# A change to a kernel

A Trainium2 kernel in raw Bass. Each change is traced through the code before it is run; then its result is given, and at the end why.

## The inputs

From the reference program:

~~~python
kernel_name = 'mk_gnn_preln_d4_gnn_r32_3cae65'
~~~

The reference program's inputs, by name, type and shape:

~~~text
x: float32 [3125, 128]
src: int32 [50000]
dst: int32 [50000]
edge_attr_64: float32 [50000, 64]
edge_weight: float32 [50000]
L0_gnn_fc_w: float32 [128, 128]
L0_gnn_fc_b: float32 [128]
L0_gnn_conv_w: float32 [2, 128, 128]
L0_gnn_conv_b: float32 [2, 128]
L0_gnn_bn_gamma: float32 [3, 128]
L0_gnn_bn_beta: float32 [3, 128]
L1_gnn_W_node: float32 [128, 128]
L1_gnn_W_edge: float32 [128, 64]
L1_gnn_a: float32 [4, 96]
L2_gnn_Wq: float32 [128, 128]
L2_gnn_bq: float32 [128]
L2_gnn_Wk: float32 [128, 128]
L2_gnn_bk: float32 [128]
L2_gnn_Wv: float32 [128, 128]
L2_gnn_bv: float32 [128]
L2_gnn_Wo: float32 [128, 128]
L2_gnn_bo: float32 [128]
L3_gnn_Wt: float32 [2, 128, 128]
L3_gnn_bt: float32 [2, 128]
L3_gnn_Wg: float32 [2, 128]
L3_gnn_bg: float32 [2]
~~~

## The kernel

This version passes the check below. Parts that the changes do not touch are left out, as marked.

~~~python
import concourse.bass as bass
from concourse import mybir
from contextlib import ExitStack
F32 = mybir.dt.float32
BF16 = mybir.dt.bfloat16
I32 = mybir.dt.int32
U32 = mybir.dt.uint32
ALU = mybir.AluOpType
ACT = mybir.ActivationFunctionType
AX = mybir.AxisListType.X
P = 128
D = 128
N = 3125
E = 50000
NB = (N + P - 1) // P
NP = NB * P
TAIL = N - (NB - 1) * P
LANES = 125
COLS = E // LANES
TILES = (E // P + NB + 15) // 16 * 16
G = 8
PAIRS = TILES // (2 * G)
GROUPS = TILES // G
SLOTS = 2 * G + 1
RING = 4
ITERS = GROUPS // RING
REC = 8
R_SRC, R_DST, R_W, R_E = 0, 1, 2, 4
# ... lines 29 to 36 left out
DEEP = 8
# ... lines 38 to 40 left out
    return sum(GROUPS for q in PASSES[:k] if q in kinds)
# ... lines 42 to 75 left out
def there(g, before=GROUPS):
    return not isinstance(g, int) or 0 <= g < before
def gnn_kernel(nc, x, src, dst, edge_attr, edge_weight, fc_w, fc_b, conv_w, conv_b, bn_gamma, bn_beta,
               W_node, W_edge, a_vec, Wq, bq, Wk, bk, Wv, bv, Wo, bo, Wt, bt, Wg, bg, out):
    ctx = ExitStack()
    with ctx:
        def sb(name, shape, dt=F32):
            return ctx.enter_context(nc.sbuf_tensor(name, shape, dt))
        def sem(name):
            return ctx.enter_context(nc.semaphore(name))
# ... lines 86 to 92 left out
        ident = sb("ident", [P, P])
        tri = sb("tri", [P, P])
        ones = sb("ones", [P, P])
        X = sb("X", [P, NB, D])
        HN = sb("HN", [P, NB, D])
        pool2 = sb("pool2", [P, 13104])
        rows = pool2[:, 0:RING * G * D].rearrange("p (a t f) -> p a t f", a=RING, t=G)
        OH = pool2[:, RING * G * D:2 * RING * G * D].rearrange("p (a t n) -> p a t n", a=RING, t=G)
        FT = pool2[:, 13104 - NP:13104]
        arena = sb("arena", [P, 3 * NB * D + NB * 8 + 2 * TILES * H])
        big = arena[:, 0:3 * NB * D + NB * 8]
        ZT = big[:, 0:NP]
        HT = big[:, NP:2 * NP]
        TAB = big[:, 2 * NP:2 * NP + NB * AW].rearrange("p (b f) -> p b f", b=NB)
        QKV = big[:, 0:3 * NP].rearrange("p (b f) -> p b f", b=NB)
        ACC = sb("ACC", [P, NB * AW])
        acc3 = ACC[:, :].rearrange("p (b f) -> p b f", b=NB)
        M = sb("M", [P, NB * H])
        m3 = M[:, :].rearrange("p (b h) -> p b h", b=NB)
        stat = sb("stat", [P, 8, NB])
        lnst = M[:, 0:NB * 6].rearrange("p (b s) -> p b s", s=6)
        meanvar = stat[:, 0:2, :].rearrange("p a b -> p (a b)").rearrange("p (b s) -> p b s", s=2)
# ... lines 115 to 117 left out
        dinv_in = sb("dinv_in", [P, NB])
        dinv_out = sb("dinv_out", [P, NB])
# ... lines 120 to 126 left out
        wT = sb("wT", [P, 8, D])
        wfc = sb("wfc", [P, 3, D])
        ust = sb("ust", [P, 8])
        wedge = sb("wedge", [P, 2, 64])
        abd = sb("abd", [P, 12])
# ... lines 132 to 137 stand in the diff
        recU = S[:, :].rearrange("p (t r) -> p t r", r=REC)
        key = sb("key", [P, TILES])
        blk_i = sb("blk_i", [P, TILES], I32)
        MT = arena[:, 3 * NB * D + NB * 8 + TILES * H:3 * NB * D + NB * 8 + 2 * TILES * H]
        rec_all = MT[:, 0:COLS * REC].rearrange("p (c r) -> p c r", r=REC)
        rec = rec_all[0:LANES, :, :]
        e_dst = FT[0:LANES, 0:COLS].bitcast(I32)
        e_src = FT[0:LANES, COLS:2 * COLS].bitcast(I32)
# ... lines 146 to 160 left out
        idx_s = tblk[:, :].bitcast(U32)
        idx_u = ZT[:, NP - TILES:NP].bitcast(U32)
        hn1 = HN[:, :, :].rearrange("p b f -> p (b f)")
        ea = hn1[0:LANES, 0:2048].rearrange("p (a f) -> p a f", a=2)
        eaT = hn1[:, 2048:2048 + 8 * LANES].rearrange("p (a f) -> p a f", a=2)
        wide = {k: arena[:, 0:DEEP * G * WIDTH[k]].rearrange("p (a t f) -> p a t f", a=DEEP, t=G) for k in HEADS}
        iota_i = rows[:, 0, 0:4, :].rearrange("p a f -> p (a f)").bitcast(I32)
# ... lines 168 to 174 stand in the diff
        tlast_i = sb("tlast_i", [P, NB], I32)
        OHF = pool2[:, 0:2 * G * P].rearrange("p (a t n) -> p a t n", a=2, n=P)
        OHT = pool2[:, 2 * G * P:4 * G * P].rearrange("p (a t n) -> p a t n", a=2, n=P)
        dstb = pool2[:, 4 * G * P:6 * G * P].bitcast(BF16).rearrange("p (a t n) -> p a t n", a=4, n=P)
        WG0 = 6 * G * P
        SB0 = WG0 + 2 * G * WW[3]
        weighed = {k: pool2[:, WG0:WG0 + 2 * G * WW[k]].rearrange("p (a t f) -> p a t f", a=2, t=G) for k in HEADS}
# ... lines 182 to 190 left out
        last = sb("last", [P, TILES])
# ... lines 192 to 210 left out
        bank = [ctx.enter_context(nc.psum_tensor(f"bank{i}", [P, 512], F32)) for i in range(8)]
# ... lines 212 to 242 left out
        s_sorted = sem("s_sorted")
        s_sign = sem("s_sign")
        s_recs = sem("s_recs")
        s_wt = sem("s_wt")
# ... lines 247 to 252 stand in the diff
        s_zt = sem("s_zt")
        s_side = sem("s_side")
        s_side_read = sem("s_side_read")
        s_gate_in = sem("s_gate_in")
        s_gate_out = sem("s_gate_out")
        s_back = sem("s_back")
        s_taken = sem("s_taken")
# ... lines 260 to 266 stand in the diff
        s_table = sem("s_table")
        s_stored = [sem(f"s_stored{k}") for k in range(len(PASSES))]
        s_idx = sem("s_idx")
        s_gate = sem("s_gate")
        s_rows = [sem(f"s_rows{i}") for i in range(RING)]
# ... lines 272 to 315 left out
        s_dve = sem("s_dve")
# ... lines 317 to 320 left out
        def records(k):
            return recU if k == 0 else recS
        def bcast(ap, shape):
            return ap.to_broadcast(shape)
        iota_p = bank[3][:, 0:P]
        iota2_p = bank[3][:, P:2 * P]
        ident_p = bank[3][:, 2 * P:3 * P]
# ... lines 328 to 334 stand in the diff
        def flow(*lanes):
            for slot in range(CHUNKS + max(lag for lag, _ in lanes)):
                for lag, work in lanes:
                    if 0 <= slot - lag < CHUNKS:
                        work(*T_CH[slot - lag])
        def before(stage, c, table):
            return CHUNKS * table[stage] + c
        @block.sync
        def _(sp):
# ... lines 344 to 356 left out
            sp.dma_start(X[:, 0:NB - 1, :], x[0:(NB - 1) * P, :].rearrange("(b p) f -> p b f", p=P)).then_inc(s_load_x, 16)
            sp.dma_start(X[0:TAIL, NB - 1, :], x[(NB - 1) * P:N, :]).then_inc(s_load_x, 16)
            sp.wait_ge(s_recdef, 1)
            sp.dma_start(rec_rows, recS[:, :, :].rearrange("p t r -> p (t r)")).then_inc(s_recinit, 16)
# ... lines 361 to 365 left out
            def store(to, of, landed, c, n):
                if n == 4:
                    sp.dma_start(to[c * 4 * P:(c + 1) * 4 * P, :].rearrange("(b p) f -> p b f", p=P), of[:, 4 * c:4 * c + 4, :]).then_inc(landed, 16)
                else:
                    sp.dma_start(to[c * 4 * P:N, :], of[0:TAIL, 4 * c, :]).then_inc(landed, 16)
# ... lines 371 to 398 left out
        def _(pool):
# ... lines 400 to 412 left out
            for k in range(len(PASSES)):
                pool.wait_ge(s_stored[k], 16 * CHUNKS)
                pool.wait_ge(s_idx, 1 if k == 0 else 2)
                idx = idx_u if k == 0 else idx_s
                for g in range(GROUPS):
                    if k in HEADS:
                        to, landed = wide[k][:, g % DEEP], s_wide[g % DEEP]
                        if g >= DEEP:
                            pool.wait_ge(s_msg, groups_before(k, ("part",)) + g - DEEP + 1)
                    else:
                        to, landed = rows[:, g % RING], s_rows[g % RING]
                        if k or g >= RING:
                            pool.wait_ge(s_part, groups_before(k, ("sum",)) + g - RING + 1)
# ... lines 426 to 430 left out
        def _(act):
# ... lines 432 to 434 left out
            for k, w in enumerate([fc_w, conv_w[0], conv_w[1]]):
                act.dma_start(wfc[:, k, :], w).then_inc(s_load_w, 16)
            for k, v in enumerate([fc_b, conv_b[0], conv_b[1], bn_gamma[0], bn_gamma[1], bn_gamma[2],
                                   bn_beta[0], bn_beta[1], bn_beta[2]]):
                act.dma_start(cols[:, k:k + 1], v.rearrange("(p o) -> p o", o=1)).then_inc(s_load_w, 16)
            for k, v in enumerate([bo, bt[0], bt[1], Wg[0], Wg[1]]):
                act.dma_start(cols[:, 9 + k:10 + k], v.rearrange("(p o) -> p o", o=1)).then_inc(s_load_w, 16)
            for k, v in enumerate([bq, bk, bv]):
                act.dma_start(bqkv[:, k, :], v.rearrange("(o f) -> o f", o=1).broadcast_to([P, D])).then_inc(s_load_w, 16)
            act.dma_start(bgb[:, :], bg.rearrange("(o f) -> o f", o=1).broadcast_to([P, 2])).then_inc(s_load_w, 16)
            def link(ins):
# ... lines 446 to 464 stand in the diff
                    g = before(stage, c, MADE)
                    act.wait_ge(s_made, g + 1)
                    to, of = ZT[:, c * 512:c * 512 + n * P], bank[4 + g % 2][:, 0:n * P]
                    if bias is None:
                        nc.scalar.activation(to, of, ACT.Copy).then_inc(s_zt, 1)
                    else:
                        nc.scalar.activation(to, of, ACT.Identity, bias=bias).then_inc(s_zt, 1)
                return work
            def gates(stage):
                def work(c, n):
                    g = before(stage, c, SIDE)
                    act.wait_ge(s_side, g + 1)
                    nc.scalar.activation(stat[:, 6, 4 * c:4 * c + n], bank[2 + g % 2][:, 0:n], ACT.Tanh,
                                         bias=bgb[:, stage - 6:stage - 5]).then_inc(s_side_read, 1)
                return work
            def only(chunk, work):
                return lambda c, n: work() if c == chunk else None
# ... lines 482 to 485 left out
            act.sem_inc(s_ue, 1)
            act.wait_ge(s_recbase, 1)
            def edge_scores(g, half):
                act.wait_ge(s_es, g + 1)
                act.sem_inc(s_gate, 1)
                nc.scalar.activation(rec[:, bass.ds(G * g, G), R_E:R_E + 4],
                                     bank[2 + half][0:LANES, 0:32].rearrange("p (c h) -> p c h", h=4), ACT.Copy).then_inc(s_esc, 1)
            for i, buf, loads in edge_loads(act):
                for half in range(2):
# ... lines 495 to 500 left out
                    nc.scalar.activation(eaT[:, half, :], bank[half][:, 0:4 * LANES], ACT.Copy).then_inc(s_eaTc, 1)
# ... lines 502 to 504 left out
            def sort_records():
# ... lines 506 to 510 left out
                for i in steps(act, PAIRS):
                    for half in range(2):
# ... lines 513 to 518 left out
                        for j in range(G):
                            nc.scalar.activation(signs[:, half, j, :], bank[j // 4][:, (j % 4) * P:(j % 4 + 1) * P], ACT.Sign,
                                                 scale=-1.0, bias=key[:, bass.ds(G * g + j, 1)],
# ... lines 522 to 532 left out
            def root():
                answer(stat[:, 3, :], stat[:, 2, :], ACT.Sqrt)
            def part_pass(k):
# ... lines 536 to 539 left out
                def transposed(g, half, slot, loads):
# ... lines 541 to 545 left out
                    nc.scalar.activation(o, dstb[:, slot, :, :].rearrange("p t n -> p (t n)"), ACT.Square,
                                         scale=-1.0, bias=lane[:, 0:1]).then_inc(s_sq, 1)
# ... lines 548 to 558 left out
                def onehots(g, half):
# ... lines 560 to 562 left out
                    for j in range(G):
                        one = recS[:, bass.ds(G * g + j, 1), :].rearrange("p t r -> p (t r)")
                        nc.scalar.activation(OHF[:, half, j, :], iota[:, 0:P], ACT.Square, scale=-1.0,
                                             bias=one[:, R_DST:R_DST + 1]).then_inc(s_osq, 1)
# ... lines 567 to 569 left out
                def exponents(p):
# ... lines 571 to 576 left out
                    for half in range(2):
# ... lines 578 to 580 left out
                        to = weighed[k][:, half, :, :]
# ... lines 582 to 585 left out
                def leave(p, which, half):
# ... lines 587 to 589 left out
                    act.sem_inc(s_gate, 1)
                    for c in range(3):
                        n = min(3, G - 3 * c)
                        nc.scalar.activation(sums[k][:, which, G * half + 3 * c:G * half + 3 * c + n, :],
                                             bank[c][:, 0:n * WW[k]].rearrange("p (t f) -> p t f", t=n), ACT.Copy).then_inc(s_sums, 1)
                def factors(p, which):
# ... lines 596 to 598 left out
                    act.sem_inc(s_gate, 1)
                    nc.scalar.activation(bank[6][:, 0:SLOTS * heads], factor[:, which, 0:SLOTS * heads], ACT.Exp).then_inc(s_factor, 1)
# ... lines 601 to 622 left out
                        onehots(2 * p - 2, 0)
            for c, n in enumerate([4, 3]):
                act.wait_ge(s_wt, c + 1)
                nc.scalar.activation(wT[:, 4 * c:4 * c + n, :].rearrange("p b f -> p (b f)"), bank[c][:, 0:n * P], ACT.Copy).then_inc(s_wtc, 1)
            root(); root()
# ... lines 628 to 636 stand in the diff
                    to = HT if layer == 0 else FT
# ... lines 638 to 664 stand in the diff
                        last = nc.tensor.transpose(bank[g % 2][:, q * P:(q + 1) * P], HN[:, 4 * c + q, :], ident[:, :])
                    last.then_inc(s_turned, 1)
                return work
# ... lines 668 to 674 stand in the diff
                return work
            def side(stage, of, column, width):
# ... lines 677 to 683 stand in the diff
                        pe.wait_ge(s_side_read, g - 1)
                    for q in range(n):
                        last = nc.tensor.matmul(bank[2 + g % 2][:, q * width:(q + 1) * width], of[:, (4 * c + q) * P:(4 * c + q + 1) * P], column,
                                                start=True, stop=True)
                    last.then_inc(s_side, 1)
                return work
            def back(stage):
                def work(c, n):
                    g = before(stage, c, MADE)
                    if stage == 0:
                        pe.wait_ge(s_relu, c + 1)
                    elif stage < 3:
                        pe.wait_ge(s_hadd, CHUNKS * (stage - 1) + c + 1)
                    else:
                        pe.wait_ge(s_zt, g + 1)
                    if g >= 2:
                        pe.wait_ge(s_taken, g - 1)
                    of = HT if stage < 3 else ZT
                    for q in range(n):
# ... lines 703 to 710 stand in the diff
                        pe.wait_ge(s_kv, b - 3)
                    nc.tensor.matmul(bank[4 + b % 4][:, 0:3 * D], FT[:, b * P:(b + 1) * P], wT[:, 1:4, :].rearrange("p a f -> p (a f)"),
                                     start=True, stop=True).then_inc(s_qkv, 1)
            def prefixes():
# ... lines 715 to 721 left out
            def edge_transposes(g, half, buf):
                if there(g - 2):
                    pe.wait_ge(s_eaTc, g - 1)
                for j in range(4):
                    last = nc.tensor.transpose(bank[half][:, j * LANES:(j + 1) * LANES],
                                               ea[:, buf, half * 512 + j * P:half * 512 + (j + 1) * P], ident[0:LANES, 0:LANES])
                last.then_inc(s_eaT, 1)
            def edge_products(g, half):
# ... lines 730 to 732 left out
                for j in range(4):
                    last = nc.tensor.matmul(bank[2 + half][0:LANES, 8 * j:8 * j + 8],
                                            eaT[:, half, j * LANES:(j + 1) * LANES], ue2[:, :], start=True, stop=True)
                last.then_inc(s_es, 1)
# ... lines 737 to 746 left out
            for i in rounds(pe, COLS // G // 2):
                for both in range(2):
                    for kind in range(2):
                        pe.wait_ge(s_hoh, 4 * i + 2 * both + kind + 1)
                        buf = 2 * both + kind
                        for j in range(G):
                            first = isinstance(i, int) and i == 0 and both == 0 and j == 0
                            final = isinstance(i, int) and i > 0 and both == 1 and j == G - 1
                            last = nc.tensor.matmul(bank[6 - 2 * kind][:, 64:64 + NB], ohlo[:, buf * 1024 + j * P:buf * 1024 + (j + 1) * P],
                                                    ohhi[:, buf, j, :], start=first, stop=final)
                        last.then_inc(s_hmm, 1)
            def sort_keys(g, half):
# ... lines 759 to 761 left out
                for q in range(2):
                    nc.tensor.matmul(bank[q][:, :], onesb[:, :], lane_diag[:, :, :].rearrange("p t n -> p (t n)"),
                                     start=True, stop=False)
                    last = nc.tensor.matmul(bank[q][:, :], c128b[:, :],
                                            dgb[:, half, 4 * q:4 * q + 4, :].rearrange("p t n -> p (t n)"), start=False, stop=True)
                last.then_inc(s_keyb, 1)
            def sort_products(g, half):
# ... lines 769 to 771 left out
                for j in range(G):
                    for part in range(3):
                        last = nc.tensor.matmul(bank[2][:, REC * j:REC * (j + 1)], permb[:, half, j, :],
                                                rec3[part][:, bass.ds(REC * (G * g + j), REC)], start=(part == 0), stop=(part == 2))
                last.then_inc(s_sorted, 1)
# ... lines 777 to 781 left out
            def edge_tables():
# ... lines 783 to 786 left out
                nc.tensor.matmul(bank[1][0:P - 1, 0:TILES], ident[:, 1:P], dcol, start=True, stop=True).then_inc(s_dT, 1)
# ... lines 788 to 797 left out
            def sum_pass(k):
                own = groups_before(k, ("sum",))
                parts = groups_before(k, ("sum",))
                ones_of = G if k < 2 else 1
                ones_before = G * own if k < 2 else 2 * G * GROUPS + own - 2 * GROUPS
                if k == 1:
                    edge_tables()
                for i in steps(pe, ITERS):
                    for q in range(RING):
                        g = RING * i + q
                        pe.wait_ge(s_ohw, ones_before + ones_of * (g + 1))
                        if parts or there(g - 2):
# ... lines 810 to 817 stand in the diff
                            if there(g - 1):
                                sort_products(g - 1, 1 - q % 2)
                if k == 0:
                    sort_products(GROUPS - 1, 1)
            def part_pass(k):
# ... lines 823 to 841 left out
                def turn_scores(p, sl):
# ... lines 843 to 845 left out
                    nc.tensor.transpose(bank[3][:, 0:P], sg16[:, sl, :, :].rearrange("p t h -> p (t h)"), ident[:, :]).then_inc(s_runT, 1)
                def turn_maxima(p):
                    pe.wait_ge(s_full, p0 + p + 1)
                    nc.tensor.transpose(bank[3][:, P:2 * P], full[:, :], ident[:, :]).then_inc(s_runTT, 1)
# ... lines 850 to 877 left out
            for c, n in enumerate([4, 3]):
                for q in range(n):
                    last = nc.tensor.transpose(bank[c][:, q * P:(q + 1) * P], wraw[:, 4 * c + q, :], ident[:, :])
                last.then_inc(s_wt, 1)
# ... lines 882 to 889 stand in the diff
            pe.wait_ge(s_feat, 1)
            part_pass(2)
            flow((0, turn(4)), (1, products))
            pe.wait_ge(s_q, NB)
# ... lines 894 to 903 stand in the diff
            asked = [0]
            v = nc.vector
            def link(ins):
                done[0] += 1
                ins.then_inc(s_dve, 1)
                dve.wait_ge(s_dve, done[0])
# ... lines 910 to 912 left out
            def ask():
                dve.sem_inc(s_sq_in, 1)
# ... lines 915 to 917 left out
            dve.sem_inc(s_abd0, 1)
# ... lines 919 to 931 left out
            dve.sem_inc(s_consts, 1)
            link(v.memset(recS[:, :, :], 0.0))
            link(v.memset(recS[:, :, R_DST], float(P)))
            dve.sem_inc(s_recdef, 1)
# ... lines 936 to 939 left out
            dve.sem_inc(s_recbase, 1)
# ... lines 941 to 988 left out
            with dve.Fori(0, NB, 1) as b:
                v.scalar_tensor_tensor(tblk[:, :], iota[:, 0:TILES], tcount[:, 1, bass.ds(b, 1)], tblk[:, :],
                                       ALU.is_ge, ALU.add).then_inc(s_masked, 1)
# ... lines 992 to 1007 left out
            for i in rounds(dve, COLS // G // 2):
                for both in range(2):
                    g = 2 * i + both
                    for kind, (blk, loc) in enumerate(((e_blk[:, :], rec[:, :, R_DST]), (e_sblk[:, :], e_sloc[:, :]))):
# ... lines 1012 to 1014 left out
                        v.tensor_tensor(ohlo[:, buf * 1024:(buf + 1) * 1024].rearrange("p (g n) -> p g n", g=G),
                                        counting.unsqueeze(1).to_broadcast([LANES, G, P]),
                                        loc[:, bass.ds(G * g, G)].unsqueeze(2).to_broadcast([LANES, G, P]), ALU.is_equal).then_inc(s_rank, 1)
                        v.tensor_tensor(ohhi[:, buf, :, :], counting[:, 0:NB].unsqueeze(1).to_broadcast([LANES, G, NB]),
                                        blk[:, bass.ds(G * g, G)].unsqueeze(2).to_broadcast([LANES, G, NB]), ALU.is_equal).then_inc(s_rank, 1)
                        dve.wait_ge(s_rank, 3 * NB + 4 * g + 2 * kind + 2)
                        dve.sem_inc(s_hoh, 1)
# ... lines 1022 to 1024 left out
            link(v.tensor_scalar(stat[:, 2, :], hist[:, 0, :], 1.0, None, ALU.max))
            ask()
            link(v.reciprocal(stat[:, 0, :], stat[:, 3, :]))
            link(v.tensor_scalar(stat[:, 1, :], hist[:, 0, :], 0.0, None, ALU.is_gt))
            link(v.tensor_tensor(dinv_in[:, :], stat[:, 0, :], stat[:, 1, :], ALU.mult))
# ... lines 1030 to 1035 stand in the diff
            def norm_stats(c, n):
                for b in range(4 * c, 4 * c + n):
                    queued(v.bn_stats(lnst[:, b, :], X[:, b, :]))
                dve.wait_ge(s_dve, done[0])
                for b in range(4 * c, 4 * c + n):
                    queued(v.bn_aggr(meanvar[:, b, :], lnst[:, b, :]))
                if c + 1 == HALF:
# ... lines 1043 to 1047 left out
                elif c + 1 == CHUNKS:
                    norm_answer(4 * HALF, NB)
            def norm_ask(lo, hi):
                dve.wait_ge(s_dve, done[0])
                link(v.tensor_scalar(stat[:, 2, lo:hi], meanvar[:, lo:hi, 1], EPS, None, ALU.add))
                dve.sem_inc(s_sq_in, 1)
                asked[0] += 1
# ... lines 1055 to 1062 stand in the diff
                g = before(stage, c, MADE)
                dve.wait_ge(s_back, g + 1)
                return bank[6 + g % 2][:, 0:n * P].rearrange("p (b f) -> p b f", b=n)
            def add_to_x(stage):
                def work(c, n):
                    of = turned_back(stage, c, n)
                    v.tensor_tensor(chunk_of(X, c, n), chunk_of(X, c, n), of, ALU.add).then_inc(s_taken, 1)
# ... lines 1070 to 1078 stand in the diff
                    v.tensor_tensor(TAB[:, 4 * c:4 * c + n, 0:D], of, dinv_in[:, 4 * c:4 * c + n].unsqueeze(2).to_broadcast([P, n, D]),
                                    ALU.mult).then_inc(s_taken, 1)
                    dve.wait_ge(s_taken, before(stage, c, MADE) + 1)
                    dve.sem_inc(s_table, 1)
                return work
            def residual(layer):
                def work(c, n):
                    dve.wait_ge(s_relu, CHUNKS * layer + c + 1)
                    h = HT[:, c * 512:c * 512 + n * P]
                    v.tensor_tensor(h, h, FT[:, c * 512:c * 512 + n * P], ALU.add).then_inc(s_hadd, 1)
                return work
            def head_table(c, n):
                of = turned_back(3, c, n)
                g = before(3, c, SIDE)
                v.tensor_copy(TAB[:, 4 * c:4 * c + n, 0:D], of).then_inc(s_taken, 1)
                dve.wait_ge(s_side, g + 1)
                scores = bank[2 + g % 2][:, 0:8 * n].rearrange("p (b f) -> p b f", b=n)
                queued(v.tensor_copy(chunk_of(at4, c, n), scores[:, :, 4:8]))
                v.tensor_copy(TAB[:, 4 * c:4 * c + n, D:D + 4], scores[:, :, 0:4]).then_inc(s_side_read, 1)
                dve.wait_ge(s_taken, before(3, c, MADE) + 1)
                dve.wait_ge(s_side_read, g + 1)
                dve.wait_ge(s_dve, done[0])
                dve.sem_inc(s_table, 1)
            def gated_table(stage):
# ... lines 1103 to 1113 stand in the diff
                    dve.sem_inc(s_table, 1)
                return work
            def with_neighbours(c, n):
                for b in range(4 * c, 4 * c + n):
                    queued(v.scalar_tensor_tensor(HN[:, b, :], acc3[:, b, 0:D], dinv_out[:, b:b + 1], HN[:, b, :], ALU.mult, ALU.add))
                dve.wait_ge(s_dve, done[0])
            def heads_divided(total, heads):
                w = D // heads
                def work(c, n):
                    return v.tensor_tensor(chunk_of(HN, c, n).rearrange("p b (h d) -> p b h d", h=heads), total[:, 4 * c:4 * c + n, :, 0:w],
                                           total[:, 4 * c:4 * c + n, :, w].unsqueeze(3).to_broadcast([P, n, heads, w]), ALU.mult)
# ... lines 1125 to 1138 left out
            def diagonals(g, half):
                if there(g - 2):
                    dve.wait_ge(s_keyb, g - 1)
                v.tensor_tensor(dgb[:, half, :, :], ident_p.unsqueeze(1).to_broadcast([P, G, P]),
                                recU[:, bass.ds(G * g, G), R_DST].unsqueeze(2).to_broadcast([P, G, P]), ALU.mult).then_inc(s_dg, 1)
            def permutations(g, half):
                dve.wait_ge(s_sign, G * (g + 1))
                if there(g - 2):
                    dve.wait_ge(s_sorted, g - 1)
                v.tensor_tensor(permb[:, half, :, :], iota2_p.unsqueeze(1).to_broadcast([P, G, P]),
                                sgnsum[:, half, :].unsqueeze(2).to_broadcast([P, G, P]), ALU.is_equal).then_inc(s_rk, 1)
# ... lines 1150 to 1171 left out
            def sum_pass(k, weighted):
                parts = groups_before(k, ("sum",))
                def prepare(g, q):
                    if there(g - RING):
                        dve.wait_ge(s_part, parts + g - RING + 1)
                    if weighted:
                        for j in range(G):
                            one = records(k)[:, bass.ds(G * g + j, 1), :].rearrange("p t r -> p (t r)")
                            v.tensor_scalar(OH[:, q % RING, j, :], iota_p, one[:, R_DST:R_DST + 1], one[:, R_W:R_W + 1],
                                            ALU.is_equal, ALU.mult).then_inc(s_ohw, 1)
                    else:
                        compare(OH[:, q % RING, :, :], k, g).then_inc(s_ohw, 1)
                if k == 0:
                    dve.wait_ge(s_recl, 16)
                    link(v.tensor_copy(idx_u[:, :], recU[:, :, R_SRC]))
                    dve.sem_inc(s_idx, 1)
# ... lines 1188 to 1195 left out
                if k == 0:
                    link(v.tensor_scalar(key[:, :], recU[:, :, R_DST], float(P), lane[:, 0:1], ALU.mult, ALU.add))
                    split(rec3, S[:, :], MT[:, 0:TILES * REC])
                    dve.wait_ge(s_stored[0], 16 * CHUNKS)
                    diagonals(0, 0)
                for i in rounds(dve, ITERS):
                    for q in range(RING):
# ... lines 1203 to 1212 left out
                        for j in range(G):
                            acc = ACC[:, bass.ds(vals[j] * AW, D)]
                            if parts or there(g - 1) or j:
                                dve.wait_ge(s_acc, G * (parts + g) + j)
# ... lines 1217 to 1225 stand in the diff
            def part_pass(k):
                n0 = groups_before(k, ("part",))
                p0 = n0 // 2
                heads = HEADS[k]
                w = D // heads
                sw = SW[k]
                def scores(p, i, u, half):
# ... lines 1233 to 1240 left out
                    if k == 2:
                        v.tensor_tensor(sm[:, :, 0:4], bank[4 + half][:, 0:4 * G].rearrange("p (t h) -> p t h", h=4), r[:, :, :], ALU.add).then_inc(s_prod, 1)
                        dve.wait_ge(s_prod, n0 + g + 1)
                        v.tensor_tensor(sm[:, :, 4:8], sm[:, :, 0:4], recS[:, bass.ds(G * g, G), R_E:R_E + 4], ALU.add).then_inc(s_edge, 1)
                        dve.wait_ge(s_edge, g + 1)
                        v.scalar_tensor_tensor(sg[:, :, 0:4], sm[:, :, 4:8], 0.2, sm[:, :, 4:8], ALU.mult, ALU.max).then_inc(s_sg, 1)
                    else:
                        for c in range(2):
                            v.tensor_tensor(r[:, 4 * c:4 * c + 4, :], bank[4 + c][:, :].rearrange("p (t f) -> p t f", t=4),
                                            r[:, 4 * c:4 * c + 4, :], ALU.mult).then_inc(s_cmp, 1)
                        dve.wait_ge(s_cmp, 2 * g + 2)
                        dve.sem_inc(s_prod, 1)
                        v.tensor_reduce(sg, r.rearrange("p t (h d) -> p t h d", h=H), AX, ALU.add).then_inc(s_sg, 1)
                def runs(p, which):
# ... lines 1255 to 1257 left out
                    v.tensor_tensor_scan(fwd[:, :], rst2[:, which, 0:P], bank[3][:, 0:P], 0.0, ALU.add, ALU.max).then_inc(s_runs, 1)
# ... lines 1259 to 1261 left out
                    v.tensor_tensor_scan(reverse(full[:, :]), reverse(rst2[:, which, 1:P + 1]), reverse(fwd[:, :]), 0.0,
                                         ALU.add, ALU.max).then_inc(s_full, 1)
# ... lines 1264 to 1353 left out
                dve.wait_ge(s_sum, G * (n0 + GROUPS))
# ... lines 1355 to 1377 left out
            link(v.tensor_scalar(bqkv[:, 0, :], bqkv[:, 0, :], 0.25, None, ALU.mult))
            flow((0, norm_stats))
            for layer in range(3):
                def channel_stats(c, n):
                    dve.wait_ge(s_zt, before(layer, c, MADE) + 1)
                    queued(v.bn_stats(bnst[:, c, :], ZT[:, c * 512:min(N, c * 512 + 512)]))
# ... lines 1384 to 1390 stand in the diff
                ask()
                link(v.reciprocal(bnv[:, 4:5], bnv[:, 3:4]))
                link(v.tensor_tensor(bnv[:, 5:6], bnv[:, 4:5], cols[:, 3 + layer:4 + layer], ALU.mult))
                link(v.tensor_tensor(bnv[:, 7:8], bnv[:, 0:1], bnv[:, 5:6], ALU.mult))
                link(v.tensor_tensor(bnv[:, 6:7], cols[:, 6 + layer:7 + layer], bnv[:, 7:8], ALU.subtract))
                dve.sem_inc(s_bnv, 1)
                if layer == 0:
# ... lines 1398 to 1405 left out
            dve.sem_inc(s_feat, 1)
# ... lines 1407 to 1412 left out
            divided = heads_divided(total, 4)
# ... lines 1414 to 1417 left out
            flow((0, add_divided))
            for b in range(NB):
                dve.wait_ge(s_qkv, b + 1)
                v.scalar_tensor_tensor(HN[:, b, :], bank[4 + b % 4][:, 0:D], 0.25, bqkv[:, 0, :], ALU.mult, ALU.add).then_inc(s_q, 1)
                v.tensor_tensor(QKV[:, b, D:3 * D], bank[4 + b % 4][:, D:3 * D], bqkv[:, 1:3, :].rearrange("p a f -> p (a f)"), ALU.add).then_inc(s_kv, 1)
            total = part_pass(3)
# ... lines 1424 to 1435 stand in the diff
                with_neighbours(c, n)
                link(v.scalar_tensor_tensor(chunk_of(X, c, n), chunk_of(HN, c, n), 0.0, chunk_of(X, c, n), ALU.max, ALU.add))
                dve.sem_inc(s_table, 1)
            flow((0, result))
# ... lines 1440 to 1458 left out
~~~

## The check

Each version is built for the chip and then run in the instruction-level simulator with its race detector on. The run must end, and the outputs must be finite and agree with the reference within bounds. A version can fail by a data race, a semaphore race, a deadlock, NaN or inf, wrong values, a read of memory that it has not written, or a refusal by the build. The simulator fills memory that was never written with NaN and refuses most reads of bytes that still belong to an earlier tile.

## Change 1, to the kernel above

~~~diff
--- before.py
+++ after.py
@@ -132,6 +132,7 @@
         ue2 = sb("ue2", [P, 8])
         cols = sb("cols", [P, 14])
         bqkv = sb("bqkv", [P, 3, D])
+        degrees = sb("degrees", [NB, 2, P])
         bgb = sb("bgb", [P, 2])
         recS = sb("recS", [P, TILES, REC])
         S = arena[:, 3 * NB * D + NB * 8:3 * NB * D + NB * 8 + TILES * H]
@@ -168,7 +169,8 @@
         ohw = OH[:, :, :, :].rearrange("p a t n -> p (a t n)").bitcast(BF16)
         sortw = big[:, 2 * NP:2 * NP + 3 * G * P].bitcast(BF16).rearrange("p (u a t n) -> p u a t n", u=3, a=2, n=P)
         dgb, signs, permb = sortw[:, 0], sortw[:, 1], sortw[:, 2]
-        rec3 = [FT[:, 0:TILES * REC // 2].bitcast(BF16), ZT[:, 0:TILES * REC // 2].bitcast(BF16), hn1[:, 0:TILES * REC // 2].bitcast(BF16)]
+        rec3 = [FT[:, NP - TILES * REC // 2:NP].bitcast(BF16), ZT[:, 0:TILES * REC // 2].bitcast(BF16),
+                pool2[:, 2 * RING * G * D:2 * RING * G * D + TILES * REC // 2].bitcast(BF16)]
         sgnsum = sb("sgnsum", [P, 2, G])
         at4 = sb("at4", [P, NB, 4])
         mreset = sb("mreset", [P, PAIRS * SLOTS + 1])
@@ -247,6 +249,7 @@
         s_wtc = sem("s_wtc")
         s_normed = sem("s_normed")
         s_nodes = sem("s_nodes")
+        s_divided = sem("s_divided")
         s_turned = sem("s_turned")
         s_ft = sem("s_ft")
         s_made = sem("s_made")
@@ -260,7 +263,13 @@
         s_bnv = sem("s_bnv")
         s_relu = sem("s_relu")
         s_hadd = sem("s_hadd")
-        s_norm = sem("s_norm")
+        s_dinv = sem("s_dinv")
+        s_degT = sem("s_degT")
+        s_deg = sem("s_deg")
+        s_spread = sem("s_spread")
+        s_spreadc = sem("s_spreadc")
+        s_sum_in = sem("s_sum_in")
+        s_weighted = sem("s_weighted")
         s_qkv = sem("s_qkv")
         s_q = sem("s_q")
         s_kv = sem("s_kv")
@@ -328,7 +337,9 @@
         T_CH = [(c, min(4, NB - 4 * c)) for c in range((NB + 3) // 4)]
         HALF = 4
         LNS = {0: 0, 3: 1, 4: 2, 6: 3}
-        NODES = {1: 0, 2: 1, 5: 2, 7: 3}
+        TURNED = {0: 0, 3: 1, 4: 2, 5: 3, 6: 4}
+        SUMS = {1: 0, 2: 1, 7: 2}
+        FLIPPED = (0, 1, 4)
         MADE = {0: 0, 1: 1, 2: 2, 3: 3, 5: 4, 6: 5, 7: 6}
         SIDE = {3: 0, 6: 1, 7: 2}
         CHUNKS = len(T_CH)
@@ -446,19 +457,22 @@
                 done[0] += 1
                 ins.then_inc(s_act, 1)
                 act.wait_ge(s_act, done[0])
-            def normed(b):
-                nc.scalar.activation(HN[:, b, :], X[:, b, :], ACT.Relu, scale=stat[:, 4, b:b + 1], bias=stat[:, 5, b:b + 1]).then_inc(s_normed, 1)
-            def norm(stage):
-                def work(c, n):
-                    if c in (0, HALF):
-                        act.wait_ge(s_norm, 2 * LNS[stage] + (1 if c == 0 else 2))
-                    for q in range(n):
-                        normed(4 * c + q)
-                return work
+            def positive(c, n):
+                act.wait_ge(s_nodes, c + 1)
+                f = FT[:, c * 512:c * 512 + n * P]
+                nc.scalar.activation(f, f, ACT.Relu).then_inc(s_sum_in, 1)
+            def spread_degrees(which, to):
+                if which == 0:
+                    act.wait_ge(s_degT, 1)
+                    nc.scalar.activation(degrees[:, :, :].rearrange("p a n -> p (a n)"), bank[0][0:NB, 0:2 * P], ACT.Copy).then_inc(s_deg, 1)
+                for c, n in T_CH:
+                    act.wait_ge(s_spread, CHUNKS * which + c + 1)
+                    nc.scalar.activation(to[:, c * 512:c * 512 + n * P], bank[c % 2][:, 0:n * P], ACT.Copy).then_inc(s_spreadc, 1)
             def turned(stage, func=ACT.Copy):
                 def work(c, n):
-                    act.wait_ge(s_turned, CHUNKS * stage + c + 1)
-                    nc.scalar.activation(FT[:, c * 512:c * 512 + n * P], bank[(CHUNKS * stage + c) % 2][:, 0:n * P], func).then_inc(s_ft, 1)
+                    g = before(stage, c, TURNED)
+                    act.wait_ge(s_turned, g + 1)
+                    nc.scalar.activation(FT[:, c * 512:c * 512 + n * P], bank[g % 2][:, 0:n * P], func).then_inc(s_ft, 1)
                 return work
             def made(stage, bias=None):
                 def work(c, n):
@@ -628,9 +642,9 @@
             for layer in range(3):
                 if layer == 0:
                     root()
-                    flow((0, norm(0)), (1, turned(0)), (1, only(0, root)), (2, made(0, cols[:, 0:1])))
+                    flow((0, turned(0, ACT.Relu)), (1, only(0, root)), (1, made(0, cols[:, 0:1])))
                 else:
-                    flow((0, turned(layer)), (1, made(layer, cols[:, layer:layer + 1])))
+                    flow((0, made(layer, cols[:, layer:layer + 1])))
                 answer(bnv[:, 3:4], bnv[:, 2:3], ACT.Sqrt)
                 act.wait_ge(s_bnv, layer + 1)
                 for c, n in T_CH:
@@ -638,27 +652,29 @@
                     nc.scalar.activation(to[:, c * 512:c * 512 + n * P], ZT[:, c * 512:c * 512 + n * P], ACT.Relu,
                                          scale=bnv[:, 5:6], bias=bnv[:, 6:7]).then_inc(s_relu, 1)
                 if layer == 0:
+                    spread_degrees(0, hn1)
                     sort_records()
             root()
-            flow((0, norm(3)), (1, turned(3)), (1, only(0, root)), (2, made(3)))
+            flow((0, turned(3, ACT.Relu)), (1, only(0, root)), (1, made(3)))
             part_pass(2)
             answer(stat[:, 4:8, :].rearrange("p h b -> p b h"), m3[:, :, 0:4], ACT.Exp, scale=-1.0)
             root()
-            flow((0, norm(4)), (1, turned(4)), (1, only(0, root)))
+            flow((0, turned(4, ACT.Relu)), (1, only(0, root)))
             part_pass(3)
             flow((0, turned(5)), (1, made(5, cols[:, 9:10])))
             root()
-            flow((0, norm(6)), (1, turned(6)), (1, only(0, root)), (2, made(6, cols[:, 10:11])), (3, gates(6)))
-            flow((0, turned(7, ACT.Relu)), (1, made(7, cols[:, 11:12])), (2, gates(7)))
+            flow((0, turned(6, ACT.Relu)), (1, only(0, root)), (1, made(6, cols[:, 10:11])), (2, gates(6)))
+            spread_degrees(1, HT)
+            flow((0, positive), (2, made(7, cols[:, 11:12])), (3, gates(7)))
         @block.tensor
         def _(pe):
             def turn(stage):
                 def work(c, n):
-                    g = CHUNKS * stage + c
+                    g = before(stage, c, TURNED)
                     if stage in LNS:
                         pe.wait_ge(s_normed, NB * LNS[stage] + 4 * c + n)
                     else:
-                        pe.wait_ge(s_nodes, before(stage, c, NODES) + 1)
+                        pe.wait_ge(s_divided, c + 1)
                     if g >= 2:
                         pe.wait_ge(s_ft, g - 1)
                     for q in range(n):
@@ -668,7 +684,12 @@
             def make(stage, w):
                 def work(c, n):
                     g = before(stage, c, MADE)
-                    pe.wait_ge(s_ft, CHUNKS * stage + c + 1)
+                    if stage in (1, 2):
+                        pe.wait_ge(s_weighted, before(stage, c, SUMS) + 1)
+                    elif stage == 7:
+                        pe.wait_ge(s_sum_in, c + 1)
+                    else:
+                        pe.wait_ge(s_ft, before(stage, c, TURNED) + 1)
                     if g >= 2:
                         pe.wait_ge(s_zt, g - 1)
                     nc.tensor.matmul(bank[4 + g % 2][:, 0:n * P], w, FT[:, c * 512:c * 512 + n * P], start=True, stop=True).then_inc(s_made, 1)
@@ -677,7 +698,7 @@
                 def work(c, n):
                     g = before(stage, c, SIDE)
                     if stage == 3:
-                        pe.wait_ge(s_ft, CHUNKS * stage + c + 1)
+                        pe.wait_ge(s_ft, before(stage, c, TURNED) + 1)
                     else:
                         pe.wait_ge(s_zt, before(stage, c, MADE) + 1)
                     if g >= 2:
@@ -703,8 +724,22 @@
                         last = nc.tensor.transpose(bank[6 + g % 2][:, q * P:(q + 1) * P], of[:, (4 * c + q) * P:(4 * c + q + 1) * P], ident[:, :])
                     last.then_inc(s_back, 1)
                 return work
+            def degree_rows():
+                pe.wait_ge(s_dinv, 1)
+                nc.tensor.transpose(bank[0][0:NB, 0:P], dinv_in[:, :], ident[:, :])
+                nc.tensor.transpose(bank[0][0:NB, P:2 * P], dinv_out[:, :], ident[:, :]).then_inc(s_degT, 1)
+                pe.wait_ge(s_deg, 1)
+            def spread_degrees(which):
+                for c, n in T_CH:
+                    g = CHUNKS * which + c
+                    if c >= 2:
+                        pe.wait_ge(s_spreadc, g - 1)
+                    for q in range(n):
+                        last = nc.tensor.matmul(bank[c % 2][:, q * P:(q + 1) * P], ident[0:NB, 4 * c + q:4 * c + q + 1].to_broadcast([NB, P]),
+                                                degrees[:, which, :], start=True, stop=True)
+                    last.then_inc(s_spread, 1)
             def products(c, n):
-                pe.wait_ge(s_ft, CHUNKS * 4 + c + 1)
+                pe.wait_ge(s_ft, before(4, c, TURNED) + 1)
                 for b in range(4 * c, 4 * c + n):
                     if b >= 4:
                         pe.wait_ge(s_q, b - 3)
@@ -810,8 +845,9 @@
                             pe.wait_ge(s_acc, G * (parts + g - 1))
                         pe.wait_ge(s_rows[q], 16 * G * (own // RING + i + 1))
                         for j in range(G):
-                            last = nc.tensor.matmul(bank[4 + 2 * (q % 2) + j // 4][:, (j % 4) * P:(j % 4 + 1) * P], OH[:, q, j, :],
-                                                    rows[:, q, j, :], start=True, stop=True)
+                            one, row = OH[:, q, j, :], rows[:, q, j, :]
+                            last = nc.tensor.matmul(bank[4 + 2 * (q % 2) + j // 4][:, (j % 4) * P:(j % 4 + 1) * P],
+                                                    row if k in FLIPPED else one, one if k in FLIPPED else row, start=True, stop=True)
                         last.then_inc(s_part, 1)
                         if k == 0:
                             sort_keys(g, q % 2)
@@ -882,8 +918,15 @@
             nc.tensor.matmul(bank[7][:, 8:16], wraw[:, 0, :], abd[:, 0:8], start=True, stop=True).then_inc(s_uemm, 1)
             pe.wait_ge(s_wtc, 2)
             for layer in range(3):
-                flow((0, turn(layer)), (1, make(layer, wfc[:, layer, :])))
+                if layer == 0:
+                    flow((0, turn(0)), (1, make(0, wfc[:, 0, :])))
+                else:
+                    flow((0, make(layer, wfc[:, layer, :])))
                 flow((0, back(layer)))
+                if layer == 0:
+                    degree_rows()
+                    spread_degrees(0)
+                    pe.wait_ge(s_spreadc, CHUNKS)
                 if layer < 2:
                     sum_pass(layer)
             flow((0, turn(3)), (1, make(3, wT[:, 0, :])), (1, side(3, FT, ust[:, :], 8)), (2, back(3)))
@@ -894,10 +937,11 @@
             pe.wait_ge(s_kv, NB)
             part_pass(3)
             flow((0, turn(5)), (1, make(5, wT[:, 4, :])), (2, back(5)))
-            for layer in range(2):
-                flow((0, turn(6 + layer)), (1, make(6 + layer, wT[:, 5 + layer, :])),
-                     (2, side(6 + layer, ZT, cols[:, 12 + layer:13 + layer], 1)), (2, back(6 + layer)))
-                sum_pass(4 + layer)
+            flow((0, turn(6)), (1, make(6, wT[:, 5, :])), (2, side(6, ZT, cols[:, 12:13], 1)), (2, back(6)))
+            spread_degrees(1)
+            sum_pass(4)
+            flow((0, make(7, wT[:, 6, :])), (1, side(7, ZT, cols[:, 13:14], 1)), (1, back(7)))
+            sum_pass(5)
         @block.vector
         def _(dve):
             done = [0]
@@ -1030,6 +1074,7 @@
             link(v.tensor_scalar(stat[:, 2, :], hist[:, 1, :], 1.0, None, ALU.max))
             ask()
             link(v.reciprocal(dinv_out[:, :], stat[:, 3, :]))
+            dve.sem_inc(s_dinv, 1)
             def per_node(s):
                 return s.unsqueeze(2).to_broadcast([P, NB, D])
             ft3 = FT[:, :].rearrange("p (b f) -> p b f", b=NB)
@@ -1055,8 +1100,8 @@
             def norm_answer(lo, hi):
                 dve.wait_ge(s_sq_out, asked[0])
                 link(v.reciprocal(stat[:, 4, lo:hi], stat[:, 3, lo:hi]))
-                link(v.scalar_tensor_tensor(stat[:, 5, lo:hi], meanvar[:, lo:hi, 0], -1.0, stat[:, 4, lo:hi], ALU.mult, ALU.mult))
-                dve.sem_inc(s_norm, 1)
+                for b in range(lo, hi):
+                    v.tensor_scalar(HN[:, b, :], X[:, b, :], meanvar[:, b, 0:1], stat[:, 4, b:b + 1], ALU.subtract, ALU.mult).then_inc(s_normed, 1)
             def chunk_of(t, c, n):
                 return t[:, 4 * c:4 * c + n, :]
             def turned_back(stage, c, n):
@@ -1070,9 +1115,16 @@
                     dve.wait_ge(s_taken, before(stage, c, MADE) + 1)
                     norm_stats(c, n)
                 return work
+            def feature_chunk(t, c, n):
+                return t[:, c * 512:c * 512 + n * P].rearrange("p (b f) -> p b f", b=n)
             def weighted_nodes(c, n):
-                v.tensor_tensor(chunk_of(HN, c, n), acc3[:, 4 * c:4 * c + n, 0:D],
-                                dinv_in[:, 4 * c:4 * c + n].unsqueeze(2).to_broadcast([P, n, D]), ALU.mult).then_inc(s_nodes, 1)
+                if 4 * P * (c + 1) > NP - TILES * REC // 2:
+                    dve.wait_ge(s_sorted, GROUPS)
+                v.tensor_tensor(feature_chunk(FT, c, n), acc3[:, 4 * c:4 * c + n, 0:D], chunk_of(HN, c, n), ALU.mult).then_inc(s_weighted, 1)
+            def sorted_rows():
+                dve.wait_ge(s_recs, 1)
+                link(v.tensor_copy(idx_s[:, :], recS[:, :, R_SRC]))
+                dve.sem_inc(s_idx, 1)
             def table_by_degree(stage):
                 def work(c, n):
                     of = turned_back(stage, c, n)
@@ -1103,11 +1155,13 @@
                 def work(c, n):
                     of = turned_back(stage, c, n)
                     g = before(stage, c, SIDE)
-                    v.tensor_copy(chunk_of(HN, c, n), of).then_inc(s_gate_in, 1)
+                    if stage == 7:
+                        v.tensor_copy(chunk_of(HN, c, n), of).then_inc(s_gate_in, 1)
                     dve.wait_ge(s_side_read, g + 1)
                     v.tensor_tensor(stat[:, 7, 4 * c:4 * c + n], stat[:, 6, 4 * c:4 * c + n], dinv_out[:, 4 * c:4 * c + n], ALU.mult).then_inc(s_gate_out, 1)
                     dve.wait_ge(s_gate_out, g - CHUNKS + 1)
-                    dve.wait_ge(s_gate_in, g - CHUNKS + 1)
+                    if stage == 7:
+                        dve.wait_ge(s_gate_in, c + 1)
                     v.tensor_tensor(TAB[:, 4 * c:4 * c + n, 0:D], of, stat[:, 7, 4 * c:4 * c + n].unsqueeze(2).to_broadcast([P, n, D]),
                                     ALU.mult).then_inc(s_taken, 1)
                     dve.wait_ge(s_taken, before(stage, c, MADE) + 1)
@@ -1217,9 +1271,6 @@
                             v.tensor_tensor(acc, acc, bank[4 + 2 * (q % 2) + j // 4][:, (j % 4) * P:(j % 4 + 1) * P], ALU.add).then_inc(s_acc, 1)
                 if k == 0:
                     permutations(GROUPS - 1, 1)
-                    dve.wait_ge(s_recs, 1)
-                    link(v.tensor_copy(idx_s[:, :], recS[:, :, R_SRC]))
-                    dve.sem_inc(s_idx, 1)
                 if k == 1:
                     dve.wait_ge(s_dst, 32)
                 dve.wait_ge(s_acc, G * (parts + GROUPS))
@@ -1384,7 +1435,8 @@
                 if layer == 0:
                     flow((0, channel_stats))
                 else:
-                    flow((0, weighted_nodes), (3, channel_stats))
+                    dve.wait_ge(s_spreadc, CHUNKS)
+                    flow((0, weighted_nodes), (2, lambda c, n: sorted_rows() if layer == 1 and c == 2 else None), (3, channel_stats))
                 dve.wait_ge(s_dve, done[0])
                 link(v.bn_aggr(bnv[:, 0:2], bnst[:, :, :].rearrange("p a b -> p (a b)")))
                 link(v.tensor_scalar(bnv[:, 2:3], bnv[:, 1:2], EPS, None, ALU.add))
@@ -1424,12 +1476,15 @@
             link(v.tensor_scalar(total[:, :, :, 16], total[:, :, :, 16], 1.0e-30, None, ALU.max))
             link(v.reciprocal(total[:, :, :, 16], total[:, :, :, 16]))
             divided = heads_divided(total, 8)
-            flow((0, lambda c, n: divided(c, n).then_inc(s_nodes, 1)), (3, add_to_x(5)))
+            flow((0, lambda c, n: divided(c, n).then_inc(s_divided, 1)), (3, add_to_x(5)))
             flow((0, gated_table(6)))
             sum_pass(4, False)
             def next_nodes(c, n):
-                with_neighbours(c, n)
-                dve.sem_inc(s_nodes, 1)
+                to = feature_chunk(FT, c, n)
+                v.tensor_tensor(to, acc3[:, 4 * c:4 * c + n, 0:D], feature_chunk(HT, c, n), ALU.mult).then_inc(s_weighted, 1)
+                dve.wait_ge(s_weighted, before(7, c, SUMS) + 1)
+                v.tensor_tensor(to, to, feature_chunk(ZT, c, n), ALU.add).then_inc(s_nodes, 1)
+            dve.wait_ge(s_spreadc, 2 * CHUNKS)
             flow((0, next_nodes), (3, gated_table(7)))
             sum_pass(5, False)
             def result(c, n):
~~~

### Trace

1. The diff in order.
- `degrees` [25,2,128] is added, 1024 B per partition.
- `rec3[0]` moves to `FT[1536:3200]` and `rec3[2]` from `hn1` to `pool2[8192:9856]`.
- Semaphores `s_divided`, `s_dinv`, `s_degT`, `s_deg`, `s_spread`, `s_spreadc`, `s_sum_in` and `s_weighted` come in; `s_norm` goes.
- Maps `TURNED`, `SUMS` and `FLIPPED` replace `NODES`.
- ScalarE loses `norm`, gains `positive` and `spread_degrees`, and moves ReLU into `turned`.
- TensorE gets new waits in `turn`, `make`, `side` and `products`, plus `degree_rows`, `spread_degrees` (banks 0, 1) and swapped operands for k in 0, 1, 4.
- VectorE normalizes into HN, writes `weighted_nodes` and `next_nodes` into FT, moves the `idx_s` write, and copies to HN in `gated_table` only at stage 7.

2. Constants: NB=25, NP=3200, CHUNKS=7 (last n=1), TILES=416, GROUPS=52. `TILES * REC // 2` is 1664. FT starts at pool2 column 9904, OH ends at 8192, and `rec3[2]` ends at 9856, so it touches neither. The total space cannot be formed; growth is 1 KiB. Other views of pool2[8192:9856] in left-out lines cannot be judged.

3. Does the swap give the right layout? `row` [edges,D] stationary and `one` [edges,nodes] moving give out[feature,node], 128 by 128, the same PSUM slice size. `acc3[:, b, 0:D]` is then feature by node. `weighted_nodes` multiplies by HN, which must hold dinv_in along columns. k=5 is not flipped, and `result` still uses `with_neighbours`, node by feature. The layouts agree.

4. The spread: the transposes put dinv_in in bank[0][0:25,0:128] and dinv_out in columns 128:256. ScalarE copies both after `s_degT` 1, and TensorE waits `s_deg` 1. The matmul with `ident[0:NB, b:b+1]` broadcast to 128 columns gives out[m,n]=degrees[b,which,n] on all 128 partitions. K=25, fp32, start partition 0: legal. For c=2, which=0, it waits for `s_spreadc` 1; for c=2, which=1, g=9 waits for 8, i.e. seven plus chunk 0. Both match the bank parity.

5. Are banks 0 and 1 free when it begins? For which=0, `make(0)` waited `s_ft` 7, so ScalarE has read every transposed chunk. `pe.wait_ge(s_spreadc, CHUNKS)` then precedes `sort_keys`, which rewrites the banks. For which=1, `make(6)` waited for `s_ft` 35. `s_dinv` is raised after linked writes of both inverses.

6. Who touches HN around the new VectorE writes? `ea` and `eaT` lie in `hn1` and are read by TensorE. ScalarE waited for `s_es` in `edge_scores` before `root(); root()`, and VectorE waited for those answers through `ask()`, so its first normalized write is ordered. ScalarE overwrites `hn1` in `spread_degrees(0, hn1)` only after `s_turned` 7, so the transposes of HN have ended. The sort no longer uses HN, and VectorE waits `s_spreadc` 7 before reading. HN must last to layer 2; no printed line writes it between.

7. Stage 6 normalizes into HN while stage 5 transposes from it. `add_to_x(5)` waits `s_back` for chunk c, and TensorE issued `turn(5)` of c before it; the Trainium skill (TensorE) states matmuls complete in program order. At c=3 blocks 0..15 have been read, at c=6 all 25. `divided` writes run three slots ahead but touch later chunks, and the final ones precede c=4. With HALF=4 the first answer covers 0:16; slot 6 writes chunk 6, blocks 24. No overlap.

8. Normalization arithmetic: (X-mean)*rstd, then ReLU after the transpose, equals the old fused form. `stat[:,4]` is linked before use, and meanvar is covered by `dve.wait_ge(s_dve, done[0])` in `norm_ask`. ScalarE's later Exp into `stat[:,4:8]` follows `s_turned`, which follows `s_normed`. Counts are 25 per LN, and TensorE waits NB*LNS+4c+n: 4 first, 16 at c=3, 25 last; stage 6 ends at 100.

9. Could the second `root` lock? ScalarE now needs `turned` chunks 0 and 1 first. These need 8 normalized blocks, all in the first answer 0:16, which the old ScalarE `norm` of chunks 0 and 1 also needed before that root. The timing of that answer is in left-out lines 1043-1047.

10. FT against the sort: chunks 0, 1, 2 reach columns 512, 1024, 1536, not above 1536, so no wait and no overlap with `rec3[0]`. Chunk 3 gives 2048 and waits `s_sorted` 52. TensorE raises 52 from `sort_products(51)`, whose permutation VectorE issued at the end of its `sum_pass(0)`. TensorE then waits `s_weighted` 1, already reachable. `rec3[1]` in ZT is overwritten by `made(1)` only after `s_made`, behind the sort products in order.

11. `sorted_rows` runs at slot 4, after `channel_stats(0)`. That needs ScalarE out of `sort_records`, whose printed needs are already met. Pool waits `s_idx` 2 only for pass 1, whose table comes later. VectorE reads recS for pass 1 after this `s_recs` wait. Ordered.

12. Counters: `TURNED` gives 0, 7, 14, 21, 28 on `s_ft` and `s_turned`, bank g%2 on both engines. Stage 5 uses `s_divided` c+1. `s_weighted` runs 1..7, 8..14, 15..21; `next_nodes` waits 14+c+1. `s_nodes` now rises only there, and `positive` waits c+1. `s_gate_in` rises only at stage 7, wait c+1. `s_gate_out` at stage 6 has g-7+1=c+1.

13. Stage 7 pipeline, slot s=3. TensorE `side` of chunk 2 needs ZT 2, made at ScalarE slot 4 after `positive(4)`, needing `next_nodes(4)`, behind `gated(0)` at VectorE slot 3. That needs `back(0)` and `gates(0)`: TensorE slot 1 after ZT 0 at ScalarE slot 2, gates at ScalarE slot 3. ScalarE slot 3 needs `next_nodes(3)`, issued before `gated(0)`. No cycle. Draining slots after chunk 6 only relax this.

14. Data at stage 7: ZT chunk c is read by `next_nodes(c)` before `made(7)` replaces it, through `s_nodes`, `s_sum_in`, `s_made`. HT holds dinv_out after `s_spreadc` 14; its range 3200:6400 is clear of TAB at 6400. ScalarE writes HT after all `divided` work, so the heads' arena data is finished. acc*dinv_out+Z matches the former sum; ReLU in `positive` matches the former `turned(7, ACT.Relu)`.

15. Weighing: no printed line gives a fault. The riskiest new access is the write of FT by `weighted_nodes` while the sort still reads `rec3[0]`; it is closed by `dve.wait_ge(s_sorted, GROUPS)` from chunk 3 and by the offset 1536. The residue is unseen users of pool2[8192:9856] and the 1 KiB. The forecast is a pass.

Verdict before the run: it passes the check (chance of passing: 83 in 100).

### Result

The version passed the check. It also gave the right result on a Trainium2 chip.

## Why change 1 passed

A near version failed with a data race:

~~~text
PsumBankConflict: PSUM bank conflict (core 0): DVE WRITE(bank3) and the earlier Activation READ(bank3) both use PSUM bank 3, partitions 0-31, and nothing orders them: the earlier instruction is Activation instruction #188 and engine DVE is only synchronized with Activation instructions through #181.
Prior Instruction I-9760 : ACT Activation wait:S[s_spread]>=6 out=[dt.float32@HN_set+2560:[[3200, 128], [1, 512]]] in=[dt.float32@bank3_set:[[512, 128], [1, 512]], 0, 1, 0] func=ActivationFunctionType.Copy  update:S[s_spreadc]++1
Current Instruction I-20532 : DVE TensorCopy out=[dt.float32@bank3_set:[[512, 128], [1, 128]]] in=[dt.float32@iota_set:[[512, 128], [1, 128]]]  update:S[s_dve]++1
~~~

From that version to this one (the hunks that bear on the fault; 3 others are left out):

~~~diff
--- before.py
+++ after.py
@@ -465,8 +465,8 @@
                 if which == 0:
                     act.wait_ge(s_degT, 1)
-                    nc.scalar.activation(degrees[:, :, :].rearrange("p a n -> p (a n)"), bank[2][0:NB, 0:2 * P], ACT.Copy).then_inc(s_deg, 1)
+                    nc.scalar.activation(degrees[:, :, :].rearrange("p a n -> p (a n)"), bank[0][0:NB, 0:2 * P], ACT.Copy).then_inc(s_deg, 1)
                 for c, n in T_CH:
                     act.wait_ge(s_spread, CHUNKS * which + c + 1)
-                    nc.scalar.activation(to[:, c * 512:c * 512 + n * P], bank[2 + c % 2][:, 0:n * P], ACT.Copy).then_inc(s_spreadc, 1)
+                    nc.scalar.activation(to[:, c * 512:c * 512 + n * P], bank[c % 2][:, 0:n * P], ACT.Copy).then_inc(s_spreadc, 1)
             def turned(stage, func=ACT.Copy):
                 def work(c, n):
@@ -727,6 +727,6 @@
             def degree_rows():
                 pe.wait_ge(s_dinv, 1)
-                nc.tensor.transpose(bank[2][0:NB, 0:P], dinv_in[:, :], ident[:, :])
-                nc.tensor.transpose(bank[2][0:NB, P:2 * P], dinv_out[:, :], ident[:, :]).then_inc(s_degT, 1)
+                nc.tensor.transpose(bank[0][0:NB, 0:P], dinv_in[:, :], ident[:, :])
+                nc.tensor.transpose(bank[0][0:NB, P:2 * P], dinv_out[:, :], ident[:, :]).then_inc(s_degT, 1)
                 pe.wait_ge(s_deg, 1)
             def spread_degrees(which):
@@ -736,5 +736,5 @@
                         pe.wait_ge(s_spreadc, g - 1)
                     for q in range(n):
-                        last = nc.tensor.matmul(bank[2 + c % 2][:, q * P:(q + 1) * P], ident[0:NB, 4 * c + q:4 * c + q + 1].to_broadcast([NB, P]),
+                        last = nc.tensor.matmul(bank[c % 2][:, q * P:(q + 1) * P], ident[0:NB, 4 * c + q:4 * c + q + 1].to_broadcast([NB, P]),
                                                 degrees[:, which, :], start=True, stop=True)
                     last.then_inc(s_spread, 1)
@@ -927,4 +927,5 @@
                     degree_rows()
                     spread_degrees(0)
+                    pe.wait_ge(s_spreadc, CHUNKS)
                 if layer < 2:
                     sum_pass(layer)
~~~

The spread shares PSUM with VectorE's constants and the sort. It stays in banks 0 and 1: `bank[c % 2][:, 0:n * P]`, written by TensorE and read by ScalarE. The sort's first use of them is `sort_keys`, by TensorE, behind `pe.wait_ge(s_spreadc, CHUNKS)`, so all seven ScalarE reads have completed. At the start, `make(0)` has waited for all seven `s_ft` increments, so the transposed chunks have been read too.

The near version used `bank[2 + c % 2]`. Its message names ScalarE's read at `S[s_spread]>=6`, output `HN_set+2560`: chunk 5, since 5 * 512 is 2560, hence bank 3. VectorE's copy of `iota` into the first 128 columns of bank 3, the region of `iota_p`, was ordered with ScalarE only through #181, while the read is #188. A TensorE wait alone would not order VectorE; moving the spread off bank 3 removes this pair, and the wait covers the sort's reuse of banks 0 and 1.

The rule comes from the message and the PSUM page of the Trainium skill: two engines on one bank and quadrant need an order, whatever the columns. The near version on a chip: not run.

The trace in hindsight. The forecast was right. Step 5 decided it: `s_ft` 7 frees banks 0 and 1, and the `s_spreadc` wait precedes `sort_keys`. It did not set the choice of banks against `iota_p` in bank 3, which is what the near version broke.

Step 11 is false in "Pool waits `s_idx` 2 only for pass 1": `1 if k == 0 else 2` makes every pass after 0 wait for 2. The order claimed still holds.

Step 9 rested on left-out lines 1043-1047, and step 2 left open other views of `pool2[8192:9856]` and the space total. The pass settles these for the simulator and the build; the correct chip result agrees.

To carry over. When a temporary result moves into a PSUM bank, list every engine that next reads or writes anywhere in that bank, constants included, and find that engine's own ordering after the last read; a wait on TensorE alone does not hold back a VectorE write.
